# A change to a kernel

A Trainium2 kernel in Tile. Each change is traced through the code before it is run; then its result is given, and at the end why.

## The inputs

From the reference program:

~~~python
kernel_name = 'mk_conv_attn_hybrid_d4_conv_nhwc96_9a5938'
~~~

The reference program's inputs, by name, type and shape:

~~~text
x: float32 [4, 64, 64, 96]
L0_conv_in_proj_w: float32 [384, 96]
L0_conv_conv_w: float32 [192, 1, 3, 3]
L0_conv_conv_b: float32 [192]
L0_conv_x_proj_weight: float32 [4, 38, 192]
L0_conv_dt_projs_weight: float32 [4, 192, 6]
L0_conv_dt_projs_bias: float32 [4, 192]
L0_conv_A_logs: float32 [768, 16]
L0_conv_Ds: float32 [768]
L0_conv_direction_Bs: float32 [4, 16]
L0_conv_pf_w1: float32 [32, 2]
L0_conv_pf_b1: float32 [32]
L0_conv_pf_w2: float32 [4, 32]
L0_conv_pf_b2: float32 [4]
L0_conv_ln_g: float32 [192]
L0_conv_ln_b: float32 [192]
L0_conv_out_proj_w: float32 [96, 192]
L1_conv_in_proj_w: float32 [384, 96]
L1_conv_conv_w: float32 [192, 1, 3, 3]
L1_conv_conv_b: float32 [192]
L1_conv_x_proj_w: float32 [4, 38, 192]
L1_conv_dt_projs_w: float32 [4, 192, 6]
L1_conv_dt_projs_b: float32 [4, 192]
L1_conv_A_logs: float32 [768, 16]
L1_conv_Ds: float32 [768]
L1_conv_out_norm_g: float32 [192]
L1_conv_out_norm_b: float32 [192]
L1_conv_out_proj_w: float32 [96, 192]
L1_conv_ffn_in_w: float32 [768, 192]
L1_conv_ffn_in_b: float32 [768]
L1_conv_ffn_dw1: float32 [768, 1, 1, 1]
L1_conv_ffn_dw3: float32 [768, 1, 3, 3]
L1_conv_ffn_dw5: float32 [768, 1, 5, 5]
L1_conv_ffn_ln_g: float32 [768]
L1_conv_ffn_ln_b: float32 [768]
L1_conv_ffn_out_w: float32 [96, 768]
L1_conv_ffn_out_b: float32 [96]
L1_conv_skip_scale: float32 [1]
L2_attn_Wqkv: float32 [96, 288]
L2_attn_bqkv: float32 [288]
L2_attn_Wff: float32 [96, 96]
L2_attn_bff: float32 [96]
L2_ffn_W1: float32 [384, 96]
L2_ffn_b1: float32 [384]
L2_ffn_W2: float32 [96, 384]
L2_ffn_b2: float32 [96]
L3_attn_w1: float32 [192, 96]
L3_attn_bn1_gamma: float32 [192]
L3_attn_bn1_beta: float32 [192]
L3_attn_bn1_mean: float32 [192]
L3_attn_bn1_var: float32 [192]
L3_attn_r: float32 [192, 192]
L3_attn_i: float32 [192, 192]
L3_attn_rb: float32 [192]
L3_attn_ib: float32 [192]
L3_attn_w2: float32 [96, 192]
L3_attn_bn2_gamma: float32 [96]
L3_attn_bn2_beta: float32 [96]
L3_attn_bn2_mean: float32 [96]
L3_attn_bn2_var: float32 [96]
L3_ffn_W1: float32 [384, 96]
L3_ffn_b1: float32 [384]
L3_ffn_W2: float32 [96, 384]
L3_ffn_b2: float32 [96]
~~~

## The kernel

This version passes the check below. Parts that the changes do not touch are left out, as marked.

~~~python
import math
from contextlib import ExitStack
from types import SimpleNamespace
import numpy as np
import concourse.bass as bass
import concourse.tile as tile
from concourse import mybir
from concourse.masks import make_identity
F32 = mybir.dt.float32
F16 = mybir.dt.float16
F8 = mybir.dt.float8e5
U32 = mybir.dt.uint32
AF = mybir.ActivationFunctionType
ALU = mybir.AluOpType
AX = mybir.AxisListType
PSUM = bass.MemoryType.PSUM
DRAM = bass.MemoryType.DRAM
B = 4
HW = 64
L = HW * HW
C = 96
DI = 192
NS = 16
ND = 4
SEG = 1024
NSEG = L // SEG
CH = 512
NCH = L // CH
NF = 33
HID = 768
GC = 32
GS = 128 // GC
NCB = DI // GC
NSG = NS // GS
NG = NCB * NSG
class Kit:
    def __init__(self, tc, pool):
        self.tc, self.nc = tc, tc.nc
        nc = self.nc
        self.ident = self.t(pool, [128, 128], "ident")
        make_identity(nc, self.ident)
        self.eps = self.t(pool, [128, 1], "eps")
        nc.vector.memset(self.eps, 1e-5)
    @staticmethod
    def t(pool, shape, tag, dtype=F32, bufs=None):
        kw = {} if bufs is None else {"bufs": bufs}
        return pool.tile(shape, dtype, tag=tag, name=tag, **kw)
    def load(self, pool, src, tag, dtype=F32):
        x = self.t(pool, list(src.shape), tag, dtype)
        self.nc.sync.dma_start(x, src)
        return x
    def rstd(self, out, var, eps=None):
        n = out.shape[0]
        self.nc.scalar.activation(out, var, AF.Sqrt, bias=(eps or self.eps)[:n])
        self.nc.vector.reciprocal(out, out)
    def averaging(self, pool, n, m, count, tag):
        x = self.t(pool, [n, m], tag)
        self.nc.vector.memset(x, 1.0 / count)
        return x
    def ln_parts(self, pool, psum, xs, avg, avg_v, tag="ln", bufs=None, xm=None):
        nc = self.nc
        n, w = xs[0].shape
        m = avg_v.shape[1]
        mean = self.t(psum, [n, w], "m")
        for i, x in enumerate(xs):
            nc.tensor.matmul(mean, avg, x, start=i == 0, stop=i == len(xs) - 1)
        if xm is None:
            xm = self.t(pool, [n, len(xs), w], tag + "_xm", bufs=bufs)
        var = self.t(psum, [m, w], "m")
        for i, x in enumerate(xs):
            nc.vector.tensor_sub(xm[:, i], x, mean)
            sq = self.t(pool, [n, w], tag + "_sq", bufs=bufs)
            nc.scalar.activation(sq, xm[:, i], AF.Square)
            nc.tensor.matmul(var, avg_v, sq, start=i == 0, stop=i == len(xs) - 1)
        rs = self.t(pool, [m, w], tag + "_rs")
        self.rstd(rs, var)
        return xm, rs
class Weave:
    def __init__(self):
        self.extra, self.later = [], []
        self.main, self.pending, self.busy = iter(()), None, False
    def matmul(self):
        self.pending = self.extra.pop(0) if self.extra else self.main
        next(self.pending, None)
        self.extra += self.later
        self.later = []
    def evacuate(self):
        if self.pending is not None:
            next(self.pending, None)
            self.pending = None
    def start(self, main):
        self.main, self.busy = self._until_done(main), True
    def _until_done(self, main):
        yield from main
        self.busy = False
    def finish(self):
        while self.busy or self.extra or self.later:
            self.evacuate()
            self.matmul()
        self.evacuate()
class Layer:
    def __init__(self, s, a, pre, x_in):
        k, w = s.k, s.w
        nc = k.nc
        self.x_in, self.ordered = x_in, pre == "L0_"
        load = lambda name: k.load(w, a[pre + name], pre + name)
        self.in_w, self.conv_b, self.dtb = load("in_wT"), load("conv_b"), load("dtb")
        self.neg_a = load("A_logs")
# ... lines 109 to 115 left out
        for kd in range(ND):
# ... lines 117 to 121 left out
            for half in range(2):
                ps = k.t(s.ps, [C, DI], "m")
                nc.tensor.matmul(ps, down[:, half * C : (half + 1) * C], up, start=True, stop=True)
                nc.scalar.copy(proj[:, half, 0:C], ps[:, 0:C])
                nc.scalar.copy(proj[:, half, C + 2 * NS :], ps[:, C:])
            nc.sync.dma_start(self.proj[kd], proj)
        self.bias_bc = None
        if self.ordered:
            self.bias_bc = k.t(w, [128, ND], pre + "dir_bc")
            nc.sync.dma_start(self.bias_bc[C:], a[pre + "dirBC"])
        conv_w = k.load(s.seg, a[pre + "conv_w"], "conv_w")
        self.diag = k.t(w, [C, 2, 9, GC], pre + "diag")
        for half in range(2):
            for tap in range(9):
                nc.vector.tensor_scalar_mul(self.diag[:, half, tap, :], s.eye[:C], conv_w[:, half, tap : tap + 1])
        if self.ordered:
            self.weight_x = k.t(s.dram, [L, DI], pre + "weight_x", bufs=1)
            ds = k.load(s.seg, a[pre + "Ds"], "ds")
            for c in range(NCH):
                turned = k.t(s.ps, [ND, CH], "m")
                for j in range(CH // 128):
                    nc.tensor.transpose(
                        turned[:, j * 128 : (j + 1) * 128], s.fuse[:, c * (CH // 128) + j, :], k.ident
                    )
                part = k.t(s.core, [ND, CH], "h", bufs=4)
                nc.vector.tensor_copy(part, turned)
                ps = k.t(s.ps_t, [128, 2, CH], "t")
                for j in range(CH // 128):
# ... lines 150 to 155 left out
                    )
                rows = k.t(s.core, [128, 2, 2 * DI], "hc", bufs=3)
                nc.scalar.copy(rows, ps[:, :, : 2 * DI])
                nc.sync.dma_start(
                    self.weight_x[c * CH : (c + 1) * CH, :].rearrange("(j p) d -> p j d", p=128),
                    rows.rearrange("p a (b d) -> p (a b) d", d=DI),
                )
        else:
            ds = k.t(s.core, [128, ND, DI], "h", bufs=4)
            nc.sync.dma_start(ds, a[pre + "Ds"].unsqueeze(0).to_broadcast([128, ND, DI]))
            self.weight_x = k.t(w, [128, DI], pre + "weight_x")
            nc.vector.tensor_reduce(self.weight_x, ds.rearrange("p k d -> p d k"), AX.X, ALU.add)
class Stream:
    def __init__(self, k, ctx, a, x, x1, y1):
        self.k, self.nc, nc = k, k.nc, k.nc
        pool = lambda name, bufs, **kw: ctx.enter_context(k.tc.tile_pool(name="s_" + name, bufs=bufs, **kw))
        self.w, self.seg, self.core, self.tmp = pool("w", 1), pool("seg", 1), pool("core", 3), pool("tmp", 1)
        self.ps_y = pool("ps_y", 1, space=PSUM)
        self.ps_u = pool("ps_u", 1, space=PSUM)
        self.ps_t = pool("ps_t", 2, space=PSUM)
        self.ps = pool("ps", 1, space=PSUM)
        self.dram = pool("dram", 2, space=DRAM)
        w = self.w
        self.x1, self.y1 = x1, y1
        self.gavg = k.load(w, a["gavg"], "gavg")
        self.spread = k.load(w, a["spread"], "spread")
        self.gather_y = k.load(w, a["gather_y"], "gather_y")
        self.eye = k.load(w, a["eye_blocks"], "eye")
        self.order = k.load(w, a["scan_idx"], "scan_idx", U32)
        self.back = k.load(w, a["scan_inv"], "scan_inv", U32)
        self.out_w = k.load(w, a["L0_out_wT"], "out_w")
        self.fuse = k.t(w, [128, L // 128, ND], "fuse")
        fusion_weights(k, self, a, self.fuse)
        self.layers = [Layer(self, a, "L0_", x), Layer(self, a, "L1_", x1)]
        self.bc = k.t(w, [128, 2, NSG, SEG], "bc")
        self.pads = [k.t(w, [C, 2, 18, HW + 2], f"pad{n}") for n in range(2)]
        for pad in self.pads:
            nc.gpsimd.memset(pad, 0.0)
        self.weave = Weave()
        self.hooks = []
        self.zeros = k.t(w, [C, GC], "zeros")
        nc.gpsimd.memset(self.zeros, 0.0)
        self.put, self.left = 0.0, 0.0
    def front(self, bt):
        k, nc, lay = self.k, self.nc, bt.lay
        x = lay.x_in[:, bt.b, :]
        bt.x_tok = k.t(self.dram, [L, DI], "x_tok")
        bt.dx_tok, bt.z_tok = (k.t(self.dram, [L, DI], n, bufs=3) for n in ("dx_tok", "z_tok"))
        stats = k.t(self.tmp, [C, NCH, 6], "gn_stats")
        strips = L // SEG
        tiles = {}
        def load(s):
            xs = k.t(self.core, [C, SEG], "da", bufs=4)
            nc.sync.dma_start(xs, x[:, s * SEG : (s + 1) * SEG])
            return xs
        def load_strip(s):
            tiles[s] = load(s), k.t(self.tmp, [C, 2, HW], "halo", bufs=2)
            for n, row in enumerate((s * 16 - 1, s * 16 + 16)):
                if 0 <= row < HW:
                    nc.sync.dma_start(tiles[s][1][:, n], x[:, row * HW : (row + 1) * HW])
        for c in range(strips):
            xs = load(c)
            for j in range(2):
                nc.vector.bn_stats(stats[:, 2 * c + j, :], xs[:, j * CH : (j + 1) * CH])
# ... lines 220 to 224 left out
        ps = k.t(self.ps, [C, 1], "m")
# ... lines 226 to 230 left out
        ps = k.t(self.ps, [C, 1], "m")
        nc.tensor.matmul(ps, self.gavg, d, start=True, stop=True)
        yield
        k.rstd(gn[:, 1:2], ps)
        def project(s):
            r0, pad = s * 16, self.pads[s % 2]
            xs, halo = tiles.pop(s)
            has = [r0 > 0, r0 + 16 < HW]
            edge = slice(0 if has[0] else 1, 2 if has[1] else 1)
            for v in (xs, halo[:, edge]):
                nc.vector.tensor_scalar(v, v, gn[:, 0:1], gn[:, 1:2], op0=ALU.subtract, op1=ALU.mult)
            for n in range(2):
                if not has[n]:
                    nc.gpsimd.memset(pad[:, :, n * 17, :], 0.0)
            for part in range(3):
                v = xs[:, part * CH : (part + 1) * CH] if part < 2 else halo[:, edge].rearrange("p r w -> p (r w)")
                ps = k.t(self.ps_t, [C, 2, CH], "t")[:, :, : v.shape[1]]
                for half in range(2):
                    nc.tensor.matmul(ps[:, half], lay.in_w[:, half * C : (half + 1) * C], v, start=True, stop=True)
                yield
                if part < 2:
                    rows = slice(1 + part * 8, 9 + part * 8)
                else:
                    rows = slice(edge.start * 17, 18, 17) if edge.stop == 2 else slice(0, 1)
                nc.scalar.copy(pad[:, :, rows, 1 : 1 + HW], ps.rearrange("p h (r w) -> p h r w", w=HW))
            stores = []
            for j in range(2):
# ... lines 258 to 266 left out
                at = r0 * HW + j * CH
                to = bt.z_tok[at : at + CH, :].rearrange("(j p) d -> p j d", p=128)
                stores.append((to, z.rearrange("p a b d -> p (a b) d")))
            yield
            for to, z in stores:
                nc.sync.dma_start(to, z)
            if s + 2 < strips:
                load_strip(s + 2)
        def convolve(s):
# ... lines 276 to 295 left out
            for blk in range(C // GC):
                xc.append(k.t(self.tmp, [128, CH], "xc", bufs=3))
                nc.scalar.activation(xc[blk], ps[blk], AF.Silu, bias=lay.conv_b[:, blk : blk + 1])
            yield
            rows = k.t(self.tmp, [128, 2, 4, DI], "y_rows")
            two, one = k.t(self.ps_t, [128, 2, CH], "t"), k.t(self.ps, [128, CH], "m")
            for blk, ps in enumerate((two[:, 0, :], two[:, 1, :], one)):
# ... lines 303 to 306 left out
                for half in range(2):
                    nc.scalar.copy(
                        rows[:, :, :, half * C + blk * GC : half * C + (blk + 1) * GC],
                        ps.rearrange("p (t h j d) -> p h j t d", h=2, j=2, d=GC)[:, half],
                    )
            to = lambda v: v[s * SEG : (s + 1) * SEG, :].rearrange("(j p) d -> p j d", p=128)
            rows = rows.rearrange("p j t d -> p (j t) d")
            dx = k.t(self.seg, [128, 2, SEG], "sp_z").rearrange("p h t -> p (h t)")[:, : SEG // 128 * DI]
            dx = dx.rearrange("p (j d) -> p j d", d=DI)
            if lay.ordered:
                nc.sync.dma_start(dx, to(lay.weight_x))
            yield
            nc.sync.dma_start(to(bt.x_tok), rows)
            if lay.ordered:
                nc.gpsimd.tensor_mul(dx, dx, rows)
            else:
                nc.gpsimd.tensor_mul(dx, rows, lay.weight_x.unsqueeze(1).to_broadcast([128, SEG // 128, DI]))
            for _ in range(3):
                yield
            nc.sync.dma_start(to(bt.dx_tok), dx)
        for s in range(strips + 1):
            if s < strips:
                yield from project(s)
            if s:
                yield from convolve(s - 1)
    def merge(self, bt):
        k, nc, tmp, lay = self.k, self.nc, self.tmp, bt.lay
        T = CH // 128
        rows_of = lambda v, n: v[n * CH : (n + 1) * CH, :].rearrange("(j p) d -> p j d", p=128)
        got, pieces, dx, z = {}, {}, [], []
        def load(tag, v, n):
            x = k.t(tmp, [128, T, DI], tag)
            nc.sync.dma_start(x, rows_of(v, n))
            return x
        def fetch(n, kd):
            g = got[n, kd] = k.t(self.core, [128, T, DI], "h", bufs=4)
            if not lay.ordered:
                nc.sync.dma_start(g, rows_of(bt.y_tok[kd], n))
                return
            for j in range(T):
                at = n * T + j
                nc.gpsimd.indirect_dma_start(
                    out=g[:, j, :],
                    out_offset=None,
                    in_=bt.y_tok[kd],
                    in_offset=bass.IndirectOffsetOnAxis(ap=self.back[:, kd, at : at + 1], axis=0),
                )
        def load_x(n):
            x = pieces[n].x = k.t(tmp, [C, CH], "x_in")
            nc.sync.dma_start(x, lay.x_in[:, bt.b, n * CH : (n + 1) * CH])
        def add(n):
            pc = pieces[n] = SimpleNamespace()
            acc = pc.acc = k.t(self.core, [128, T, DI], "hc", bufs=3)
            if lay.ordered and n > 1:
                load_x(n - 2)
            last = dx.pop()
            for kd in range(ND):
                g = got.pop((n, kd))
                if lay.ordered:
                    for j in range(T):
                        wk = self.fuse[:, n * T + j, kd : kd + 1]
                        nc.vector.scalar_tensor_tensor(acc[:, j], g[:, j], wk, last[:, j], op0=ALU.mult, op1=ALU.add)
                else:
                    nc.vector.tensor_add(acc, last, g)
                last = acc
                if n + 1 < NCH:
                    fetch(n + 1, kd)
                    if kd == 0:
                        dx.append(load("dx", bt.dx_tok, n + 1))
                yield
            stats = k.t(tmp, [128, T, 6], "ln_stats", bufs=2)
# ... lines 378 to 384 left out
        def gate(n):
            acc, mv = pieces[n].acc, pieces[n].mv
            nc.vector.reciprocal(mv[:, :, 1], mv[:, :, 1])
            if lay.ordered:
                for j in range(T):
                    m, r = mv[:, j, 0:1], mv[:, j, 1:2]
                    nc.vector.scalar_tensor_tensor(acc[:, j], acc[:, j], m, lay.ln_g, op0=ALU.subtract, op1=ALU.mult)
                    nc.vector.scalar_tensor_tensor(acc[:, j], acc[:, j], r, lay.ln_b, op0=ALU.mult, op1=ALU.add)
                nc.vector.tensor_mul(acc, acc, z.pop())
            else:
                for j in range(T):
                    m, r = mv[:, j, 0:1], mv[:, j, 1:2]
                    nc.vector.tensor_scalar(acc[:, j], acc[:, j], m, r, op0=ALU.subtract, op1=ALU.mult)
                for v, op in ((lay.ln_g, ALU.mult), (lay.ln_b, ALU.add)):
                    nc.gpsimd.tensor_tensor(acc, acc, v.unsqueeze(1).to_broadcast([128, T, DI]), op)
                nc.gpsimd.tensor_mul(acc, acc, z.pop())
            if n + 1 < NCH:
                z.append(load("z", bt.z_tok, n + 1))
            yield
        def leave(n):
            pc = pieces.pop(n)
            cols = slice(n * CH, (n + 1) * CH)
            ps = k.t(self.ps_u, [C, 2, CH], "u")
            for half in range(2):
                for j in range(T):
                    nc.tensor.transpose(
                        ps[:, half, j * 128 : (j + 1) * 128], pc.acc[:, j, half * C : (half + 1) * C], k.ident
                    )
            yield
            yt = k.t(tmp, [C, 2, CH], "yt")
            nc.scalar.copy(yt, ps)
            if not lay.ordered:
                yield
                nc.sync.dma_start(self.y1[:, bt.b, cols].rearrange("(h c) t -> c h t", c=C), yt)
                return
            ps = k.t(self.ps_y, [C, CH], "y")
            for half in range(2):
                nc.tensor.matmul(ps, self.out_w[:, half, :], yt[:, half, :], start=half == 0, stop=half == 1)
            yield
            nc.vector.tensor_add(pc.x, pc.x, ps)
            yield
            nc.sync.dma_start(self.x1[:, bt.b, cols], pc.x)
        for kd in range(ND):
            fetch(0, kd)
        dx.append(load("dx", bt.dx_tok, 0))
        z.append(load("z", bt.z_tok, 0))
        for n in range(NCH + 2):
            if n < NCH:
                yield from add(n)
            elif lay.ordered:
                load_x(n - 2)
            if 0 < n < NCH + 1:
# ... lines 437 to 439 left out
    def between(self, q, batches):
        work = []
        if q + 1 < len(batches):
            work.append(self.front(batches[q + 1]))
        if q:
            work.append(self.merge(batches[q - 1]))
        turn = 0
        while work:
            turn += 1
            for one in list(work):
                if len(work) == 2 and one is work[0] and turn % 3 == 0:
                    continue
                if next(one, self) is self:
                    work.remove(one)
    def by_columns(self, v, seg, w):
        first = self.start(seg) // HW + w
        return v.rearrange("(h w) d -> h w d", w=HW)[:, first : first + SEG // HW - w : 2, :]
    @staticmethod
    def start(seg):
        return (NSEG - 1 - seg.i if seg.reverse else seg.i) * SEG
    def fetch(self, seg):
        k, nc = self.k, self.nc
        g = seg.got = k.t(self.seg, [128, SEG // 128, DI], "x_got")
        x_tok = seg.bt.x_tok
        if seg.bt.lay.ordered:
            for j in range(SEG // 128):
                at = seg.i * (SEG // 128) + j
                self.hooks.append(
                    lambda j=j, at=at: nc.gpsimd.indirect_dma_start(
                        out=g[:, j, :],
                        out_offset=None,
                        in_=x_tok,
                        in_offset=bass.IndirectOffsetOnAxis(ap=self.order[:, seg.kd, at : at + 1], axis=0),
                    )
                )
        elif seg.kd % 2 == 0:
            at = self.start(seg)
            nc.sync.dma_start(g, x_tok[at : at + SEG, :].rearrange("(j p) d -> p j d", p=128))
        else:
            for w in range(2):
                nc.sync.dma_start(g[w * HW : (w + 1) * HW], self.by_columns(x_tok, seg, w))
    def run_hooks(self, n):
        for _ in range(min(n, len(self.hooks))):
            self.hooks.pop(0)()
    def prepare(self, seg):
        k, nc, lay, kd = self.k, self.nc, seg.bt.lay, seg.kd
        xs = seg.xs = k.t(self.seg, [C, 2, SEG], "xs")
        if seg.i == 0:
            self.proj = k.t(self.seg, [C, 2, DI + 2 * NS], "proj", bufs=2)
            nc.sync.dma_start(self.proj, lay.proj[kd])
        proj = self.proj
        for j in range(0, SEG // 128, 2):
            ps = k.t(self.ps, [C, 2, 256], "m")
            for jj in range(2):
                for half in range(2):
                    nc.tensor.transpose(
                        ps[:, half, jj * 128 : (jj + 1) * 128],
                        seg.got[:, j + jj, half * C : (half + 1) * C],
                        k.ident,
                    )
            self.put += 0.66
            yield
            nc.scalar.copy(xs[:, :, j * 128 : (j + 2) * 128], ps)
            yield
        if seg.next:
            self.fetch(seg.next)
        seg.bc_dram = k.t(self.dram, [2, NSG, GS, SEG], "bc_dram")
        seg.dt_dram = k.t(self.dram, [2, C, SEG], "dt_dram")
        z = k.t(self.seg, [128, 2, SEG], "sp_z")[:C]
        r = seg.dtu = k.t(self.seg, [C, 2, SEG], "dtu", bufs=2)
        both = k.t(self.seg, [128, 2, SEG], "dt")
        dt, bc = both[:C], both[C:, 0, :]
        chunks = [slice(j * CH, (j + 1) * CH) for j in range(SEG // CH)]
        def low(half):
            nc.scalar.activation(z[:, half], z[:, half], AF.Exp, scale=-1.0)
            nc.scalar.activation(r[:, half], z[:, half], AF.Identity, bias=1.0)
            nc.scalar.activation(r[:, half], r[:, half], AF.Identity, bias=1.0, scale=-1.0)
        rest = lambda half: nc.gpsimd.tensor_add(r[:, half], z[:, half], r[:, half])
        for half in range(2):
            bias = lay.dtb[:, kd, half : half + 1]
            to = slice(C + 2 * NS, None) if half else slice(0, C + 2 * NS)
            for j, cols in enumerate(chunks):
                ps = k.t(self.ps, [C if half else 128, CH], "m")
                for src in range(2):
                    nc.tensor.matmul(ps, proj[:, src, to], xs[:, src, cols], start=src == 0, stop=src == 1)
                self.put += 1.9
                yield
                nc.scalar.activation(z[:, half, cols], ps[:C], AF.Abs, bias=bias)
                nc.scalar.activation(dt[:, half, cols], ps[:C], AF.Relu, bias=bias)
                if half == 0 and lay.bias_bc is None:
                    nc.scalar.copy(bc[:, cols], ps[C:])
                elif half == 0:
                    nc.scalar.activation(bc[:, cols], ps[C:], AF.Identity, bias=lay.bias_bc[C:, kd : kd + 1])
                if half == 0 and j == 1:
                    nc.sync.dma_start(seg.bc_dram.rearrange("b g s t -> (b g s) t"), bc)
                if half == 1 and j == 0:
                    low(0)
                if half == 1 and j == 1:
                    rest(0)
                yield
# ... lines 540 to 549 left out
        for half in range(2):
            for j, cols in enumerate(chunks):
# ... lines 552 to 555 left out
                yield
                if half == 1 and j == 0:
                    nc.gpsimd.tensor_mul(r[:, 0], dt[:, 0], xs[:, 0])
                nc.scalar.copy(dt[:, half, cols], ps)
                if j == 1:
                    nc.sync.dma_start(seg.dt_dram[half], dt[:, half])
                yield
                if half == 0 or j == 0:
                    yield
                    yield
        yield
        nc.gpsimd.tensor_mul(r[:, 1], dt[:, 1], xs[:, 1])
        yield
    def load_states(self, seg, which, sg):
        src = seg.bc_dram[which, sg].unsqueeze(0).to_broadcast([GC, GS, SEG])
        self.nc.sync.dma_start(self.bc[:, which, sg, :], src)
    def load_dt(self, seg, cb):
        seg.dts[cb] = self.k.t(self.core, [128, SEG], "dts", bufs=2)
        src = seg.dt_dram.rearrange("h c t -> (h c) t")[cb * GC : (cb + 1) * GC, :]
        self.nc.sync.dma_start(seg.dts[cb], src.unsqueeze(1).to_broadcast([GC, GS, SEG]))
    def spread_u(self, seg, cb):
        half, blk = divmod(cb, NCB // 2)
        rows = slice(blk * GC, (blk + 1) * GC)
        seg.u = self.k.t(self.ps_u, [128, SEG], "u")
        for j in range(SEG // CH):
            cols = slice(j * CH, (j + 1) * CH)
            self.nc.tensor.matmul(
                seg.u[:, cols], self.spread[rows, :], seg.dtu[rows, half, cols], start=True, stop=True
            )
        self.put += 1.9
    def decay(self, seg, cb, sg):
        g = cb * NSG + sg
        da = self.k.t(self.core, [128, SEG], "da", bufs=4)
        self.nc.scalar.activation(da, seg.dts[cb], AF.Exp, scale=seg.bt.lay.neg_a[:, seg.kd, g : g + 1])
        return SimpleNamespace(seg=seg, cb=cb, sg=sg, g=g, da=da)
    def enter(self, gr):
        gr.t = self.k.t(self.ps_t, [128, SEG], "t")
        self.nc.vector.tensor_mul(gr.t, gr.seg.u, self.bc[:, 0, gr.sg, :])
    def recur(self, gr):
        seg = gr.seg
        gr.h = self.k.t(self.core, [128, SEG], "h", bufs=4)
        start = 0.0 if seg.i == 0 else seg.state[:, gr.g : gr.g + 1]
        order = slice(None, None, -1) if seg.reverse else slice(None)
        self.nc.vector.tensor_tensor_scan(
            gr.h[:, order], gr.da[:, order], gr.t[:, order], start, op0=ALU.mult, op1=ALU.add
        )
    def keep(self, gr):
        last = 0 if gr.seg.reverse else SEG - 1
        self.nc.scalar.copy(gr.seg.state[:, gr.g : gr.g + 1], gr.h[:, last : last + 1])
    def leave(self, gr):
        gr.hc = self.k.t(self.core, [128, SEG], "hc", bufs=3)
        self.nc.gpsimd.tensor_mul(gr.hc, gr.h, self.bc[:, 1, gr.sg, :])
    def collect(self, gr):
        k, nc, seg, cb = self.k, self.nc, gr.seg, gr.cb
        if gr.sg == 0 and cb % 2 == 0:
            seg.y = k.t(self.ps_y, [128, CH], "y")
        if gr.sg:
# ... lines 613 to 624 left out
        if gr.sg == 0:
            self.keep_busy(gr)
        if gr.sg == NSG - 1 and cb % 2:
            yc = k.t(self.tmp, [128, CH], "yc", bufs=2)
            nc.scalar.copy(yc, seg.y)
            self.weave.later.append(self.turn(seg, cb // 2, yc))
    def keep_busy(self, gr):
        half_slot, least, one = 3.6, 2.1, 0.48
        had = self.left + self.put
        at = gr.cb % 2 * GC
        while had < least:
            self.nc.tensor.matmul(
                gr.seg.y[at : at + GC, :256],
                self.zeros,
                gr.seg.bt.lay.diag.rearrange("p h t c -> p (h t c)")[:, :256],
                start=False,
                stop=False,
                tile_position=(0, at),
            )
            had += one
        self.left, self.put = max(0.0, had - half_slot), 0.0
    def turn(self, seg, pair, yc):
        k, nc = self.k, self.nc
        if pair == 0:
            seg.rows = k.t(self.tmp, [128, 2, CH // 128, DI], "y_rows")
        ps = k.t(self.ps, [128, CH // 128, 128], "m")
        for j in range(CH // 128):
            nc.tensor.transpose(ps[:, j, :], yc[:, j * 128 : (j + 1) * 128], k.ident)
        self.put += 0.66
        yield
        nc.scalar.copy(seg.rows[:, :, :, pair * 64 : (pair + 1) * 64], ps.rearrange("p j (f d) -> p f j d", f=2))
        if pair == 2:
            rows, to = seg.rows.rearrange("p f t d -> p (f t) d"), seg.bt.y_tok[seg.kd]
            if seg.bt.lay.ordered or seg.kd % 2 == 0:
                at = self.start(seg)
                nc.sync.dma_start(to[at : at + SEG, :].rearrange("(j p) d -> p j d", p=128), rows)
            else:
                for w in range(2):
                    nc.sync.dma_start(self.by_columns(to, seg, w), rows[w * HW : (w + 1) * HW])
        yield
    def run(self):
        k, nc, weave = self.k, self.nc, self.weave
        batches = [SimpleNamespace(lay=lay, b=b) for lay in self.layers for b in range(B)]
        segs = []
        for bt in batches:
            for kd in range(ND):
                for i in range(NSEG):
                    reverse = kd >= 2 and not bt.lay.ordered
                    segs.append(SimpleNamespace(bt=bt, kd=kd, i=i, reverse=reverse, dts={}, next=None))
                    if len(segs) > 1:
                        segs[-2].next = segs[-1]
        slots = [(seg, cb, sg) for seg in segs for cb in range(NCB) for sg in range(0, NSG, 2)]
        first_of = lambda slot: (slot[0].kd, slot[0].i, slot[1], slot[2]) == (0, 0, 0, 0)
        with k.tc.manual_schedule():
            for _ in self.front(batches[0]):
                pass
            self.fetch(segs[0])
            self.run_hooks(len(self.hooks))
            weave.start(self.prepare(segs[0]))
            weave.finish()
            for which in range(2):
                for sg in range(NSG):
                    self.load_states(segs[0], which, sg)
            self.load_dt(segs[0], 0)
            now, before = [], []
            def flush():
                for gr in before:
                    self.keep(gr)
                    self.collect(gr)
                weave.finish()
            for n, (seg, cb, sg) in enumerate(slots):
                follows = seg.next
                if first_of(slots[n]):
                    flush()
                    before = []
                    seg.bt.y_tok = [k.t(self.dram, [L, DI], f"y_tok{kd}") for kd in range(ND)]
                    self.between(batches.index(seg.bt), batches)
                    self.spread_u(seg, 0)
                    now = [self.decay(seg, 0, which) for which in range(2)]
                if (cb, sg) == (0, 0):
                    self.run_hooks(len(self.hooks))
                    if seg.i == 0:
                        state = k.t(self.tmp, [128, NG], "state", bufs=2)
                    seg.state = state
                    if follows:
                        weave.start(self.prepare(follows))
                if sg == 0 and cb + 1 < NCB:
                    self.load_dt(seg, cb + 1)
                elif sg == 0 and follows:
                    self.load_dt(follows, 0)
                for gr in now:
                    self.enter(gr)
                    if cb == NCB - 1 and follows:
                        self.load_states(follows, 0, gr.sg)
                after = slots[n + 1] if n + 1 < len(slots) else None
                coming = []
                for which in range(2):
                    weave.evacuate()
                    if after and not first_of(after):
                        coming.append(self.decay(after[0], after[1], after[2] + which))
                    if which == 0:
                        for gr in before:
                            self.keep(gr)
                    spread = sg and after and which == 0
                    if spread:
                        weave.matmul()
                        if not first_of(after):
                            self.spread_u(after[0], after[1])
                    if before:
                        self.collect(before[which])
                    if not spread:
                        weave.matmul()
                    if which == 0:
                        self.recur(now[0])
                self.leave(now[0])
                if cb == NCB - 1 and follows:
                    self.load_states(follows, 1, now[0].sg)
                self.recur(now[1])
                self.leave(now[1])
                if cb == NCB - 1 and follows:
                    self.load_states(follows, 1, now[1].sg)
                self.run_hooks(1)
                if cb == NCB - 1 and sg and follows:
                    weave.finish()
                before, now = now, coming
            flush()
            for _ in self.merge(batches[-1]):
                pass
def scan_layers(k, a, x, x1, y1):
    with ExitStack() as ctx:
        Stream(k, ctx, a, x, x1, y1).run()
def fusion_weights(k, s, a, fuse):
    nc = k.nc
    w1 = k.load(s.seg, a["L0_pf_w1T"], "pf_w1")
    b1 = k.load(s.seg, a["L0_pf_b1"], "pf_b1")
    w2 = k.load(s.seg, a["L0_pf_w2T"], "pf_w2")
    logits = k.t(s.ps_y, [128, L // 128, ND], "y")
    for c in range(NCH):
        co = k.t(s.core, [2, CH], "h", bufs=4)
        nc.sync.dma_start(co, a["coords"][:, c * CH : (c + 1) * CH])
        ps = k.t(s.ps, [32, CH], "m")
        nc.tensor.matmul(ps, w1, co, start=True, stop=True)
        hid = k.t(s.core, [33, CH], "da", bufs=4)
        nc.scalar.activation(hid[0:32], ps, AF.Gelu, bias=b1)
        nc.vector.memset(hid[32:33], 1.0)
        for j in range(CH // 128):
# ... lines 771 to 773 left out
    red = k.t(s.core, [128, L // 128], "hc", bufs=3)
    nc.vector.tensor_reduce(red, logits, AX.X, ALU.max)
    full = [128, L // 128, ND]
    nc.vector.tensor_sub(fuse, logits, red.unsqueeze(2).to_broadcast(full))
# ... lines 778 to 781 left out
def layer1_ffn(k, a, x_in, y_in, x_out):
    nc = k.nc
    NT = HID // 128
    ROWS = 32
    PW = HW + 4
    with ExitStack() as ctx:
        pool = lambda name, bufs, **kw: ctx.enter_context(k.tc.tile_pool(name="f1" + name, bufs=bufs, **kw))
        w, io, work = pool("w", 1), pool("io", 2), pool("work", 2)
        psd, psc = pool("psd", 1, space=PSUM), pool("psc", 2, space=PSUM)
        ps = pool("ps", 2, space=PSUM)
# ... lines 792 to 806 left out
        for t in range(NT):
# ... lines 808 to 811 left out
            if t % 2 == 0:
                for tap in range(25):
                    nc.gpsimd.tensor_scalar_mul(diag[:, t // 2, tap, :], eye, taps[:, t, tap : tap + 1])
        cb = k.t(w, [C, 1], "cb")
        p1 = k.t(ps, [C, 1], "m")
# ... lines 817 to 823 left out
        for b in range(B):
            for r0 in range(0, HW, ROWS):
                lo, hi = max(0, r0 - 2), min(HW, r0 + ROWS + 2)
                y = k.t(io, [C, 2, (ROWS + 4) * HW], "y")
                nc.sync.dma_start(
                    y[:, :, : (hi - lo) * HW], y_in[:, b, lo * HW : hi * HW].rearrange("(h c) t -> c h t", c=C)
                )
                x = k.t(io, [C, ROWS * HW], "x")
                nc.sync.dma_start(x, x_in[:, b, r0 * HW : (r0 + ROWS) * HW])
                hc = k.t(io, [128, NT, ROWS * HW], "hc", bufs=1)
                for t in range(NT):
                    pad = k.t(work, [128, ROWS + 4, PW], "pad", bufs=3)
                    nc.gpsimd.memset(pad, 0.0)
                    for ra in range(lo, hi, 8):
                        rb = min(ra + 8, hi)
                        pi = k.t(psc, [128, CH], "c")
                        n = (rb - ra) * HW
                        for half in range(2):
                            nc.tensor.matmul(
                                pi[:, :n],
                                in_w[:, half, t * 128 : (t + 1) * 128],
                                y[:, half, (ra - lo) * HW : (rb - lo) * HW],
                                start=half == 0,
                                stop=half == 1,
# ... lines 848 to 854 left out
                    if t % 2:
                        to = hc[:, t, :].rearrange("p (r w) -> p r w", w=HW)
                        for tap in range(25):
                            dy, dx = divmod(tap, 5)
                            win, wt = pad[:, dy : dy + ROWS, dx : dx + HW], taps[:, t, tap : tap + 1]
                            if tap == 0:
                                nc.vector.tensor_scalar_mul(to, win, wt)
                            else:
                                nc.vector.scalar_tensor_tensor(to, win, wt, to, op0=ALU.mult, op1=ALU.add)
                        continue
                    pc = [k.t(psd, [128, CH], f"d{i}") for i in range(4)]
# ... lines 866 to 878 left out
                    for i in range(4):
                        for j in range(4):
                            nc.scalar.copy(
                                hc[i * 32 : (i + 1) * 32, t, j * CH : (j + 1) * CH], pc[i][j * 32 : (j + 1) * 32, :]
                            )
                for j in range(ROWS // 8):
# ... lines 885 to 889 left out
                    pp = k.t(ps, [C, CH], "m")
                    at = (r0 - lo) * HW + j * CH
                    for half in range(2):
                        nc.tensor.matmul(
# ... lines 894 to 900 left out
class Turns:
    def __init__(self):
        self.queue, self.active = [], []
    def run(self, live):
        while self.queue or self.active:
            while self.queue and len(self.active) < live:
                self.active.append(self.queue.pop(0))
            for job in list(self.active):
                if next(job, self) is self:
                    self.active.remove(job)
class Norm:
    def __init__(self, k, w, psum, work):
        self.k, self.psum, self.work = k, psum, work
        self.avg = k.averaging(w, C, 32, C, "avg")
        self.center = k.t(w, [C, C], "center")
        k.nc.vector.tensor_scalar_add(self.center, k.ident[:C, :C], -1.0 / C)
        self.rows_of = k.t(w, [128, C], "rows_of")
        k.nc.vector.memset(self.rows_of, 0.0)
        for j in range(4):
            k.nc.vector.memset(self.rows_of[j * 32 : j * 32 + 1, :], 1.0)
    def __call__(self, xs, xm, out):
        k, nc = self.k, self.k.nc
        sq = k.t(self.work, [C, 4, CH], "ln_sq", bufs=2)
        for j in range(4):
# ... lines 925 to 927 left out
            nc.scalar.activation(sq[:, j], p, AF.Square)
            nc.scalar.copy(xm[j], p)
        yield
        var = k.t(self.psum, [128, CH], "m")
# ... lines 932 to 946 left out
class Ffn:
    def __init__(self, k, w, a, pre, psum, work, turns):
        self.k, self.psum, self.work, self.turns = k, psum, work, turns
        self.norm = Norm(k, w, psum, work)
        self.busy, self.waiting, self.running = False, 0, 0
        def quantized(name):
            src = a[pre + name]
            x = k.load(w, src, "q_" + name)
            q = k.t(w, list(src.shape), "q8_" + name, F8)
            k.nc.vector.tensor_copy(q, x, saturate=False)
            return x, q
        _, self.w1 = quantized("W1T")
        _, self.w2 = quantized("W2T")
        self.b1, q = quantized("b1")
        k.nc.vector.tensor_copy(self.b1, q)
        self.b2, q = quantized("b2")
        k.nc.vector.tensor_copy(self.b2, q)
    def __call__(self, xs, store):
        k, nc = self.k, self.k.nc
        while self.busy or self.waiting + self.running > 4:
            yield
        self.busy = True
# ... lines 969 to 971 left out
        def out(j, rs):
            nc.vector.tensor_tensor(xq[:, j], xm[:, j], rs, ALU.mult, saturate=False)
            self.turns.active.append(self.layers(xq[:, j], xs[j], lambda o: store(j, o)))
        yield from self.norm(xs, [xm[:, j] for j in range(4)], out)
        self.busy = False
    def layers(self, xq, x, store):
# ... lines 978 to 982 left out
        for m in range(3):
# ... lines 984 to 986 left out
            h = k.t(work, [128, CH], "h16", F16)
            nc.scalar.copy(h, ps)
            yield
            nc.vector.tensor_scalar(h, h, self.b1[:, m : m + 1], 0.0, op0=ALU.add, op1=ALU.max)
            nc.gpsimd.tensor_copy(hq[:, m, :], h, saturate=False)
        yield
        ps = k.t(self.psum, [C, CH], "m")
# ... lines 994 to 996 left out
        o = k.t(work, [C, CH], "o16", F16)
        nc.scalar.copy(o, ps)
        yield
        nc.vector.tensor_scalar(o, o, self.b2, None, op0=ALU.add)
        to = k.t(work, [C, CH], "o", bufs=2)
        nc.vector.tensor_add(to, x, o)
        yield
        store(to)
        self.running -= 1
def layer2(k, a, x_in, x_out):
    nc = k.nc
    with ExitStack() as ctx:
        pool = lambda name, bufs, **kw: ctx.enter_context(k.tc.tile_pool(name="l2" + name, bufs=bufs, **kw))
        w, io, work = pool("w", 1), pool("io", 2), pool("work", 3)
        ps, ps_kv = pool("ps", 7, space=PSUM), pool("ps_kv", 1, space=PSUM)
# ... lines 1012 to 1020 left out
        nc.vector.tensor_copy(wq, p)
        chunks = lambda q: [slice((q * 4 + j) * CH, (q * 4 + j + 1) * CH) for j in range(4)]
        def attend(im):
            while im.b and ims[im.b - 1].m is None or im.b > 1 and ims[im.b - 2].stored < NCH:
# ... lines 1025 to 1072 left out
        def finish(im, q):
            while im.m is None:
                yield
            xs = []
            for cols in chunks(q):
                p = k.t(ps, [C, CH], "m")
                nc.tensor.matmul(p, im.m, im.tn[:, cols], start=True, stop=True)
                yield
                xa = im.x[:, cols]
                nc.vector.scalar_tensor_tensor(xa, xa, bff, p, op0=ALU.add, op1=ALU.add)
                xs.append(xa)
            yield
            cols = chunks(q)
            def store(j, o):
                nc.sync.dma_start(x_out[:, im.b, cols[j]], o)
                im.stored += 1
            yield from ffn(xs, store)
# ... lines 1090 to 1097 left out
def fold_batch_norms(k, w, a):
    nc = k.nc
    with k.tc.tile_pool(name="l3bn", bufs=1) as pool:
# ... lines 1101 to 1127 left out
def layer3(k, a, x_in, x_out):
    nc = k.nc
    with ExitStack() as ctx:
        pool = lambda name, bufs, **kw: ctx.enter_context(k.tc.tile_pool(name="l3" + name, bufs=bufs, **kw))
        w, ps, dram = pool("w", 1), pool("ps", 8, space=PSUM), pool("dram", 2, space=DRAM)
# ... lines 1133 to 1145 left out
        def normed(b, q, tn):
            quad = slice(q * 4 * CH, (q + 1) * 4 * CH)
            nc.sync.dma_start(tn[:, quad], x_in[:, b, quad])
            xs = [tn[:, cols] for cols in chunks(q)]
            yield from ffn.norm(xs, xs, lambda j, rs: nc.vector.tensor_mul(xs[j], xs[j], rs))
# ... lines 1151 to 1271 left out
def net(tc, a, out):
    with ExitStack() as ctx:
        k = Kit(tc, ctx.enter_context(tc.tile_pool(name="const", bufs=1)))
        dram = ctx.enter_context(tc.tile_pool(name="dram", bufs=1, space=DRAM))
        x1 = k.t(dram, [C, B, L], "x1")
        x2 = k.t(dram, [C, B, L], "x2")
        x3 = k.t(dram, [C, B, L], "x3")
        y1 = k.t(dram, [DI, B, L], "y1")
        scan_layers(k, a, a["x"], x1, y1)
        layer1_ffn(k, a, x1, y1, x2)
        layer2(k, a, x2, x3)
        layer3(k, a, x3, out)
# ... lines 1284 to 1298 left out
    return idx, np.argsort(idx, axis=1).astype(np.int32)
def constants():
    c = {}
    for name, order in zip(("scan_idx", "scan_inv"), scan_orders()):
# ... lines 1303 to 1308 left out
    one = np.kron(np.eye(GC), np.ones((1, GS)))
    c["spread"] = np.tile(one, (C // GC, 1))
    c["gather_y"] = one.T
    c["eye_blocks"] = np.tile(np.eye(32), (4, 1))
    c["gavg"] = np.kron(np.eye(32), np.full((3, 3), 1.0 / 3.0))
    c["head_mask"] = np.kron(np.eye(6), np.full((16, 16), 16.0**-0.5))
    def wave(n, period):
        t = 2 * np.pi * (n % period) / period
        return np.cos(t), np.sin(t)
    n64 = np.arange(64)
    co, si = wave(np.outer(n64, n64), 64)
    rows = np.concatenate([co[:NF], -si[1 : NF - 1]])
# ... lines 1321 to 1389 left out
def kernel(**inputs):
# ... lines 1391 to 1394 left out
    for name, v in laid_out({n: np.asarray(v) for n, v in inputs.items()}).items():
        arrays[f"in_{name}"] = v
        aps[name] = nc.dram_tensor(f"in_{name}", v.shape, mybir.dt.from_np(v.dtype), kind="ExternalInput").ap()
    out = nc.dram_tensor("out_0", (C, B, L), F32, kind="ExternalOutput").ap()
# ... lines 1399 to 1404 left out
~~~

## The check

Each version is built for the chip and then run in the instruction-level simulator with its race detector on. The run must end, and the outputs must be finite and agree with the reference within bounds. A version can fail by a data race, a semaphore race, a deadlock, NaN or inf, wrong values, a read of memory that it has not written, or a refusal by the build. The simulator fills memory that was never written with NaN and refuses most reads of bytes that still belong to an earlier tile. Tile gives a tile its slot at its first write; tiles of one tag take their slots in the order in which the code first writes them, while other ready work may be reordered; a deadlock over slots is found when the kernel is built. The race detector takes semaphore waits and drains, with what follows from them, as order. Queue order serves between TensorE's matmuls and transposes, except in the row-tile case below; on another engine it does not order a compute instruction's write after an earlier compute instruction's read, whatever the distance. It also counts as data races, when nothing orders them, two engines on one PSUM bank and 32-partition quadrant, reads included; two matmuls from different row tiles of one tiling mode into one bank and quadrant; and two Pool instructions in which different Q7 cores both read or both write the same 16 partitions, the cores being counted from each operand's start partition. A wait on an engine's compute instruction covers its earlier compute instructions. Most reads of SBUF or PSUM bytes last written under another tensor's name are refused, padding included.

## Change 1, to the kernel above

~~~diff
--- before.py
+++ after.py
@@ -75,6 +75,18 @@
         rs = self.t(pool, [m, w], tag + "_rs")
         self.rstd(rs, var)
         return xm, rs
+def diagonal_runs(kd, first, last):
+    at = 0
+    for s in range(2 * HW - 1):
+        i0 = max(0, s - HW + 1)
+        n, step = min(HW, s + 1) - i0, HW + 1 if kd else HW - 1
+        token = i0 * HW + (HW - 1 - (s - i0) if kd else s - i0)
+        if s % 2:
+            token, step = token + (n - 1) * step, -step
+        lo, hi = max(first, at), min(last, at + n)
+        if lo < hi:
+            yield lo, hi - lo, token + (lo - at) * step, step
+        at += n
 class Weave:
     def __init__(self):
         self.extra, self.later = [], []
@@ -192,7 +204,7 @@
         for pad in self.pads:
             nc.gpsimd.memset(pad, 0.0)
         self.weave = Weave()
-        self.hooks = []
+        self.hooks, self.runs = [], []
         self.zeros = k.t(w, [C, GC], "zeros")
         nc.gpsimd.memset(self.zeros, 0.0)
         self.put, self.left = 0.0, 0.0
@@ -340,7 +352,7 @@
             return x
         def fetch(n, kd):
             g = got[n, kd] = k.t(self.core, [128, T, DI], "h", bufs=4)
-            if not lay.ordered:
+            if not lay.ordered or kd < 2:
                 nc.sync.dma_start(g, rows_of(bt.y_tok[kd], n))
                 return
             for j in range(T):
@@ -461,7 +473,18 @@
         k, nc = self.k, self.nc
         g = seg.got = k.t(self.seg, [128, SEG // 128, DI], "x_got")
         x_tok = seg.bt.x_tok
-        if seg.bt.lay.ordered:
+        def run(to, token, n, step):
+            first, last = sorted((token, token + (n - 1) * step))
+            nc.sync.dma_start(to, x_tok[first : last + 1 : abs(step), :])
+        seg.turned = {}
+        if seg.bt.lay.ordered and seg.kd < 2:
+            for j in range(SEG // 128):
+                at = seg.i * SEG + j * 128
+                seg.turned[j] = []
+                for pos, n, token, step in diagonal_runs(seg.kd, at, at + 128):
+                    self.runs.append(lambda to=g[pos - at : pos - at + n, j, :], r=(token, n, step): run(to, *r))
+                    seg.turned[j].append((pos - at, n, step < 0))
+        elif seg.bt.lay.ordered:
             for j in range(SEG // 128):
                 at = seg.i * (SEG // 128) + j
                 self.hooks.append(
@@ -478,9 +501,10 @@
         else:
             for w in range(2):
                 nc.sync.dma_start(g[w * HW : (w + 1) * HW], self.by_columns(x_tok, seg, w))
-    def run_hooks(self, n):
-        for _ in range(min(n, len(self.hooks))):
-            self.hooks.pop(0)()
+    def run_hooks(self, n, runs=5):
+        for queue, most in ((self.hooks, n), (self.runs, runs)):
+            for _ in range(min(most, len(queue))):
+                queue.pop(0)()
     def prepare(self, seg):
         k, nc, lay, kd = self.k, self.nc, seg.bt.lay, seg.kd
         xs = seg.xs = k.t(self.seg, [C, 2, SEG], "xs")
@@ -499,7 +523,13 @@
                     )
             self.put += 0.66
             yield
-            nc.scalar.copy(xs[:, :, j * 128 : (j + 2) * 128], ps)
+            if not seg.turned:
+                nc.scalar.copy(xs[:, :, j * 128 : (j + 2) * 128], ps)
+            for jj in range(2 if seg.turned else 0):
+                for at, n, back in seg.turned[j + jj]:
+                    v = ps[:, :, jj * 128 + at : jj * 128 + at + n]
+                    at += (j + jj) * 128
+                    nc.scalar.copy(xs[:, :, at : at + n], v[:, :, ::-1] if back else v)
             yield
         if seg.next:
             self.fetch(seg.next)
@@ -655,7 +685,19 @@
         nc.scalar.copy(seg.rows[:, :, :, pair * 64 : (pair + 1) * 64], ps.rearrange("p j (f d) -> p f j d", f=2))
         if pair == 2:
             rows, to = seg.rows.rearrange("p f t d -> p (f t) d"), seg.bt.y_tok[seg.kd]
-            if seg.bt.lay.ordered or seg.kd % 2 == 0:
+            if seg.bt.lay.ordered and seg.kd < 2:
+                for j in range(SEG // 128):
+                    at = seg.i * (SEG // 128) + j
+                    self.hooks.insert(
+                        j,
+                        lambda j=j, at=at: nc.gpsimd.indirect_dma_start(
+                            out=to,
+                            out_offset=bass.IndirectOffsetOnAxis(ap=self.order[:, seg.kd, at : at + 1], axis=0),
+                            in_=rows[:, j, :],
+                            in_offset=None,
+                        ),
+                    )
+            elif seg.bt.lay.ordered or seg.kd % 2 == 0:
                 at = self.start(seg)
                 nc.sync.dma_start(to[at : at + SEG, :].rearrange("(j p) d -> p j d", p=128), rows)
             else:
@@ -679,7 +721,7 @@
             for _ in self.front(batches[0]):
                 pass
             self.fetch(segs[0])
-            self.run_hooks(len(self.hooks))
+            self.run_hooks(len(self.hooks), len(self.runs))
             weave.start(self.prepare(segs[0]))
             weave.finish()
             for which in range(2):
@@ -702,7 +744,7 @@
                     self.spread_u(seg, 0)
                     now = [self.decay(seg, 0, which) for which in range(2)]
                 if (cb, sg) == (0, 0):
-                    self.run_hooks(len(self.hooks))
+                    self.run_hooks(len(self.hooks), len(self.runs))
                     if seg.i == 0:
                         state = k.t(self.tmp, [128, NG], "state", bufs=2)
                     seg.state = state
@@ -743,7 +785,7 @@
                 self.leave(now[1])
                 if cb == NCB - 1 and follows:
                     self.load_states(follows, 1, now[1].sg)
-                self.run_hooks(1)
+                self.run_hooks(2)
                 if cb == NCB - 1 and sg and follows:
                     weave.finish()
                 before, now = now, coming
~~~

### Trace

1. Hunks in order.
 - `diagonal_runs`: a new host generator of (position, count, token, step).
 - `self.runs`: a second queue beside `self.hooks`.
 - `merge.fetch`: for ordered layers with `kd < 2`, a plain load of `bt.y_tok[kd]` into tag "h" replaces the gather.
 - `Stream.fetch`: for `kd < 2`, strided sync loads of `x_tok` into partition ranges of `x_got`, queued in `self.runs`; `seg.turned` records the pieces.
 - `run_hooks`: drains both queues.
 - `prepare`: several ACT copies PSUM "m" → `xs`, some reversed.
 - `turn`: eight indirect scatters of `y_rows` into `y_tok[kd]`, put at the head of `self.hooks`.
 - `run`: full drains take both queues, and the slot drain is `run_hooks(2)`.

2. Does `diagonal_runs` cover each 128-row block with right tokens? For kd=0 row i of diagonal s is token i*64+s-i, so the step is 63. For kd=1 it is i*64+63-(s-i), step 65. Both match `step`.
 - s=0: n=1, token 0 (or 63).
 - s=1: n=2, kd=0 tokens 1 and 64, turned to 64, step -63.
 - s=64: i0=1, n=63, first token 64+63=127 for kd=0.
 - s=126: i0=63, n=1, token 4095 (kd=0) or 4032 (kd=1).
 Lengths sum to 4096. A clipped run adds `(lo - at) * step`, with the turned step already in place. The pieces cover `at`..`at+128` without a gap.

3. Does the DRAM slice have n rows? `x_tok[first : last + 1 : abs(step), :]` spans (n-1)*step+1, so a rounded-up count is n. The existing `first : first + SEG // HW - w : 2` with w=1 spans 15 and must yield 8, so the slicing rounds up. For n=1 it gives one row. Destination `g[pos - at : pos - at + n, j, :]` is [n, 192], equal in shape. Only dim 0 moves partitions, which agrees with the Trainium skill's SBUF page.

4. Are reversed runs put back? The load puts ascending tokens in ascending partitions. When step is negative the scan order is descending, and the piece stores `step < 0`. In `prepare`, `v[:, :, ::-1] if back else v` reverses those n PSUM columns, and the destination is `(j + jj) * 128 + at`. For s=1 the partitions hold tokens 1, 64 and the columns become 64, 1, as wanted. ACT reads fp32 in PSUM along the free dimension and writes SBUF, which is legal. A negative step already serves PSUM operands in `gr.t[:, order]`. The pieces cover both 128-column halves, so `xs` has no unwritten column.

5. Could a transpose in `prepare` be written before some run of its tile? Segment 0 holds diagonals 0 to about 44, near 45 runs plus splits, roughly 52. Twelve slots at five drain up to 60, but fetch comes some slots late, so leftovers are possible. At `(cb, sg) == (0, 0)`, `self.run_hooks(len(self.hooks), len(self.runs))` precedes `weave.start(self.prepare(follows))`, so every run of `follows` is issued first. The opening call for `segs[0]` drains both queues too. Runs that `prepare(segs[0])` queues for `segs[1]` go at slot 0.

6. Tag `x_got` has one buffer. New runs are queued by `self.fetch(seg.next)`, after the four transpose pairs of the old tile are in the code. The first write of the new tile therefore follows the last read of the old one. Closures: `to=` and `r=` are bound as defaults; `run` and `x_tok` belong to that fetch call.

7. Batch crossing: runs for segment 1 of batch 0 are still queued while the first `between` runs. They hold batch 0's `x_tok`. `front` of batch 1 takes a new `x_tok`. The held tile is another one, and the drain comes right after `between`.

8. The scatter reads `rows`, tag "y_rows", one buffer in `tmp`. Could the next `seg.rows` be written before some deferred scatter is issued, which would lock the slot? A segment has 6*2=12 slots. The last group (cb 5, sg 3) is collected in slot 0 of the next segment, `which == 1`, so `weave.later` gets `turn`; the `matmul` that follows moves it to `extra`.
 Slot 1: sg=2, `which == 0`, `weave.matmul()` runs the transposes. At `which == 1`, `evacuate` does the copy and inserts eight hooks at the head. The end of slot 1 runs j=0,1; slot 2 runs 2,3; slot 3 runs 4,5; slot 4 runs 6,7.
 The next `pair == 0` comes from cb=1, sg=3 (slot 3), collected in slot 4; its transposes are in slot 5 and its first copy into new `rows` follows in slot 5. All eight scatters precede that. The margin is exact, and positive.

9. Do fetch hooks for kd 2 disturb this? They are appended at the tail, while `insert(j, ...)` uses indices 0 to 7, so scatters go first. Fetch hooks then have slots 5 to 11 and the full drain at slot 0. `convolve` also uses "y_rows", inside `between`. Before it the finished segment is kd=3, which stores by the old branch, and no scatter is pending.

10. Scatter contents: `rows[:, j, :]` is [128, 192], and offset `self.order[:, seg.kd, at : at + 1]` holds the tokens of positions at*128+p. The earlier store put the same row at position `at*128+p`, and the retained kd≥2 fetch uses `self.order` in that sense. Now the row lands at its token, so the plain `rows_of(bt.y_tok[kd], n)` in `merge` is in token order. Indices in one DMA are distinct as a permutation, which answers the Trainium skill's DMA page warning on repeated scatter indices. All 32 scatters of a direction cover 4096 rows.

11. Are scatters and the later merge read ordered? The DMA page says queue order does not do it; semaphores must. These are ordinary accesses to tiles: `out=to`, `in_=rows[:, j, :]`. Tile tracks them, whole-tensor overlap included, and orders the ACT rewrite of `rows` after them. kd=1's final scatters go in slots 1 to 4 of kd=2's first segment, long before the batch's `merge`.

12. One match cannot be seen: `scan_orders` is partly left out, so whether directions 0 and 1 of `scan_idx` are these alternating diagonals rests on unseen lines. Nothing printed contradicts it. Layer 1 segments get `seg.turned = {}` and the old copy and old branches.

13. Weighing: no printed line leads to a fault. The riskiest new access is the deferred scatter out of the single `y_rows` buffer, closed by `self.run_hooks(2)`, which issues the eighth in slot 4 before the write in slot 5. Remaining doubt is the unseen diagonal order, which would give wrong values. The forecast is that the version passes.

Verdict before the run: it passes the check (chance of passing: 84 in 100).

### Result

The version passed the check. It also gave the right result on a Trainium2 chip.

## Why change 1 passed

A near version was refused by the build:

~~~text
ValueError: I-1287: neuron-cc cannot compile the DMA traced at kernel.py:478. Its source access pattern on x_tok_544 is [[-12096, 2], [1, 192]] ([step, count] in elements, after Bass reshaped it to match the other side), starting at element 12288. Dim 0 has a step of -12096, and only a later dim may step backwards through DRAM. Issue one DMA for each step of dim 0, or copy in forward order and reorder afterwards (a matmul with a flipped identity reverses the partitions of finite values).
  line 1434, in kernel: r = run_bass_kernel_spmd(nc, [arrays], core_ids=[0])
~~~

From that version to this one:

~~~diff
--- before.py
+++ after.py
@@ -475,11 +475,14 @@
         x_tok = seg.bt.x_tok
         def run(to, token, n, step):
-            stop = token + (n - 1) * step + (1 if step > 0 else -1)
-            nc.sync.dma_start(to, x_tok[token : None if stop < 0 else stop : step, :])
+            first, last = sorted((token, token + (n - 1) * step))
+            nc.sync.dma_start(to, x_tok[first : last + 1 : abs(step), :])
+        seg.turned = {}
         if seg.bt.lay.ordered and seg.kd < 2:
             for j in range(SEG // 128):
                 at = seg.i * SEG + j * 128
+                seg.turned[j] = []
                 for pos, n, token, step in diagonal_runs(seg.kd, at, at + 128):
                     self.runs.append(lambda to=g[pos - at : pos - at + n, j, :], r=(token, n, step): run(to, *r))
+                    seg.turned[j].append((pos - at, n, step < 0))
         elif seg.bt.lay.ordered:
             for j in range(SEG // 128):
@@ -521,5 +524,11 @@
             self.put += 0.66
             yield
-            nc.scalar.copy(xs[:, :, j * 128 : (j + 2) * 128], ps)
+            if not seg.turned:
+                nc.scalar.copy(xs[:, :, j * 128 : (j + 2) * 128], ps)
+            for jj in range(2 if seg.turned else 0):
+                for at, n, back in seg.turned[j + jj]:
+                    v = ps[:, :, jj * 128 + at : jj * 128 + at + n]
+                    at += (j + jj) * 128
+                    nc.scalar.copy(xs[:, :, at : at + n], v[:, :, ::-1] if back else v)
             yield
         if seg.next:
~~~

The easiest place to break was the load of an odd diagonal, whose tokens run backwards. `diagonal_runs` turns odd `s`: for kd=0, s=1 it yields token 64, step -63, count 2. The near version sliced `x_tok` with that step. Its message shows the same run: start 12288 = 64*192, step -12096 = -63*192, count 2. The rule, from the message, is that dim 0 of a DRAM access pattern may not step backwards; the build refused it.

In this version `first, last = sorted(...)` and `abs(step)` make every load forward: rows 1 and 64 at step 63. That alone would leave each odd diagonal reversed, so `seg.turned` records `step < 0`, and `prepare` copies those PSUM columns with `v[:, :, ::-1]`, where ACT steps backwards along the free dimension. The copy's pieces tile each 128-column half, so all of `xs` is written in scan order.

The other tight point is the scatter out of the single `y_rows` buffer. The eight hooks are inserted in slot 1, `run_hooks(2)` issues the last pair at the end of slot 4, and the next tile's first copy comes in slot 5. Draining one per slot there is not run.

The trace in hindsight. The forecast was right. Steps 2 to 4 decided it: the tokens, the forward slice and the reversed copy, which together remove the near version's refused access. Step 3 checked the row count and shape of `x_tok[first : last + 1 : abs(step), :]` but did not name the refusal of a backward dim 0, and step 13 ranked the scatter as riskiest instead. Step 8's slot count recounts correctly. Step 12 rested on the left-out `scan_orders`; the pass settles that the directions 0 and 1 of `scan_idx` agree with `diagonal_runs` for the run inputs, and the chip result agrees.

To carry over. When a gather is replaced by strided DMAs that may run in descending order, check the sign of dim 0's step in the DRAM pattern; if the load is made forward, check that every reversed run is turned back exactly once before use.
